# A change to a kernel

A Trainium2 kernel in raw Bass. Each change is traced through the code before it is run; then its result is given, and at the end why.

## The kernel

This version passes the check below. Parts that the changes do not touch are left out, as marked.

~~~python
from contextlib import ExitStack
import numpy as np
import concourse.bass as bass
from concourse import mybir
P = 128
F32 = mybir.dt.float32
BF16 = mybir.dt.bfloat16
I32 = mybir.dt.int32
U16 = mybir.dt.uint16
ALU = mybir.AluOpType
ACT = mybir.ActivationFunctionType
AX = mybir.AxisListType
HEADS, OUT_F = 4, 64
MIX_HEADS, DIM_HEAD = 4, 32
NEG_SLOPE, LN_EPS, DEN_EPS = 0.2, 1e-5, 1e-10
LOWEST = -3.0e38
TILES = 4
RING = 4
LISTS = 8
BODY = 5
def gps_layer(nc, x_in, src_in, dst_in, ew_in, gw_in, gas_in, gad_in, wqkv_in, wout_in, bout_in,
              wr_in, br_in, w1_in, b1_in, w2_in, b2_in, out):
    N, D = x_in.shape
    E = src_in.shape[0]
    NB = -(-N // P)
    REST = N - (NB - 1) * P
    HF = HEADS * OUT_F
    ROW = HF + HEADS
    QK = MIX_HEADS * DIM_HEAD
    ADV = HEADS + QK
    HW = ROW + ADV
    FF = w1_in.shape[1]
    FC = FF // P
    KC = D // P
    GE = TILES * P
    NG = -(-E // GE)
    EREST = E - (NG - 1) * GE
    PAD = GE - EREST
# ... lines 39 to 49 left out
    with ExitStack() as ctx:
        def sb(name, shape, dt=F32):
            return ctx.enter_context(nc.sbuf_tensor(name, shape, dt))
        def sem(name):
            return ctx.enter_context(nc.semaphore(name))
        ps = ctx.enter_context(nc.psum_tensor("ps", [P, 8, 512], F32))
        x = sb("x", [P, NB, D])
        acc = sb("acc", [P, NB, ROW])
        kq = sb("kq", [P, 2, NB * P])
        adv = sb("adv", [P, NB, ADV])
        wbig = sb("wbig", [P, KC, HW])
        wqk = sb("wqk", [P, KC, 2 * QK])
        wout = sb("wout", [P, D])
        w1 = sb("w1", [P, KC, FF])
        w2 = sb("w2", [P, FC, D])
        b1 = sb("b1", [P, FC])
        b1r = sb("b1r", [FC, P])
        b2b = sb("b2b", [P, D])
        wrb = sb("wrb", [P, D])
        brb = sb("brb", [P, 1])
        boutb = sb("boutb", [P, D])
        avec = sb("avec", [P, 2, HF])
        stats = sb("stats", [P, BODY, 6])
        mv = sb("mv", [P, NB, 2])
        rstd = sb("rstd", [P, NB])
        sd = sb("sd", [P, NB])
        eps = sb("eps", [P, 1])
        xn = sb("xn", [P, BODY, D])
        xnT = sb("xnT", [P, BODY, KC, P])
        hst = sb("hst", [P, BODY, ROW])
        iota = sb("iota", [P, P])
        ident = sb("ident", [P, P])
        part = sb("part", [P, 1])
        tri = sb("tri", [P, P])
        nodeid = sb("nodeid", [P, NB])
        blkbase = sb("blkbase", [P, NB])
# ... lines 86 to 90 left out
        dl = sb("dl", [NG, GE], I32)
        du = sb("du", [NG, GE], U16)
        dn = sb("dn", [NG, 8], I32)
        mm = sb("mm", [NG, 3], I32)
# ... lines 95 to 100 left out
        dcr = sb("dcr", [P, LISTS, TILES], I32)
        dmr = sb("dmr", [P, LISTS, TILES], I32)
        dlast = sb("dlast", [P, TILES], I32)
        dstb = sb("dstb", [P, LISTS, GE], U16)
        G = sb("G", [P, RING, TILES, ROW])
        free = G[:, :, :, :].rearrange("p q k c -> p (q k c)")
        aprod = free[:, 0:2 * KC * HF].rearrange("p (s c n) -> p s c n", s=2, c=KC)
        gsc = free[:, 0:BODY * D].rearrange("p (j n) -> p j n", j=BODY)
        ob = free[:, (BODY + 2) * D:(BODY + 6) * D].rearrange("p (j n) -> p j n", j=4)
        msg = sb("msg", [P, 2, TILES, ROW])
        oh = sb("oh", [P, 2, TILES, P])
        ohT = sb("ohT", [P, 2, GE], BF16)
# ... lines 113 to 116 left out
        Rsb = sb("Rsb", [P, 2])
        negR = sb("negR", [P, 2])
        Rlast = sb("Rlast", [P, NB])
        fsc = sb("fsc", [P, 2])
        fscM = sb("fscM", [P, 2])
# ... lines 122 to 127 stand in the diff
        rden = sb("rden", [P, 2, NB, HEADS])
        wtok = sb("wtok", [P, NB])
        wprod = sb("wprod", [P, D])
        wide = sb("wide", [P, NB * P])
        dm = wide[0:NG, 0:GE].bitcast(I32)
        parts = hst[:, 0:2, :]
        iotab = wide[:, :].rearrange("p (b n) -> p b n", b=NB)
        hT = wide[:, 0:2 * FC * P].rearrange("p (s c n) -> p s c n", s=2, c=FC)
        cnt = sb("cnt", [P, NB, 3])
        mw = sb("mw", [P, NB])
        rank = sb("rank", [P, NB])
        wrow = kq[:, 0, :]
# ... lines 140 to 146 stand in the diff
                     ).split():
            S[name] = sem("s_" + name if not name.startswith("s_") else name)
        s_x = [sem(f"ld_x{i}") for i in range(NB // BODY)]
        s_tab = [sem(f"s_tab{i}") for i in range(BODY)]
        s_list = [sem(f"s_list{i}") for i in range(LISTS)]
        s_g = [sem(f"gathered{i}") for i in range(RING)]
        s_out = [sem(f"s_out{i}") for i in range(4)]
# ... lines 154 to 162 stand in the diff
                        step(None, q)
                for g in range((LOOPS - 1) * LISTS, NG):
                    step(g, g % LISTS)
            return run
        numbers = iter(range(1000))
# ... lines 168 to 173 left out
        def load_ranges(eng, regs, cursor, slot):
            eng.load([r for k in range(2) for r in regs[slot + k]], meta[0:1, bass.ds(eng.snap(cursor, min_val=0, max_val=NG // 2 - 1) * 6, 6)])
            eng.reg_add(cursor, cursor, 1)
        def blocks_of(eng, regs, slot):
            return tuple(eng.snap(r, min_val=0, max_val=NB - 1) for r in regs[slot])
        @block.sync
# ... lines 180 to 189 stand in the diff
                    else:
# ... lines 191 to 205 stand in the diff
                sp.dma_start(low_d[:, :], dn[:, 6:7]).then_inc(S["dlst"], 16)
                sp.dma_start(dstm_d.rearrange("(g j) -> g j", j=GE), dm).then_inc(S["dlst"], 16)
                sp.wait_ge(S["const"], 3)
                sp.wait_ge(S["dlst"], 64)
                sp.dma_start(dstm_d[E:NG * GE].rearrange("(a j) -> a j", a=1), neg1[:, :]).then_inc(S["dlst"], 16)
                sp.dma_start(meta[:, :], meta_d.rearrange("(a g) c -> a (g c)", a=1)).then_inc(S["meta"], 16)
# ... lines 212 to 227 stand in the diff
                        sp.wait_ge(S["ohG"], m)
                        sp.sem_inc(S["sp_go"], 1)
                        sp.reg_add(m, m, 1)
                    r = sp.snap(row, min_val=0, max_val=NG - 2) if g is None else g
                    last = g == NG - 1
                    sp.dma_start(dstb[:, q, :], dstu_d[bass.ds(r, 1), :].to_broadcast([P, GE])).then_inc(s_list[q], 16)
                    sp.dma_start(dmr[:, q, :], dstm_d[bass.ds(r * GE, GE)].rearrange("(p k) -> p k", k=TILES)).then_inc(s_list[q], 16)
                    for tile, array in ((srcr, src_in), (wtr, ew_in), (dcr, dst_in)):
                        if last:
                            sp.dma_start(tile[0:PREST, q, :], array[full:E].rearrange("(p k) -> p k", k=TILES)).then_inc(s_list[q], 16)
                            sp.dma_start(tile[PREST:P, q, :], array[E - PAD:E].rearrange("(p k) -> p k", k=TILES)).then_inc(S["ld_pad"], 16)
# ... lines 239 to 245 stand in the diff
                sp.dma_start(wrow, w_d.rearrange("(a b) p -> a (b p)", a=1).to_broadcast([P, NB * P])).then_inc(S["wrow"], 16)
                for t in range(NB):
                    rows = P if t < NB - 1 else REST
                    sp.wait_ge(S["fo"], t + 1)
                    sp.dma_start(out[t * P:t * P + rows, :], ob[0:rows, t % 4, :]).then_inc(s_out[t % 4], 16)
# ... lines 251 to 253 left out
        def _(gp):
            gp.memset(x[:, NB - 1, :], 0.0).then_inc(S["const"], 1)
            gp.memset(dlast[:, :], -1).then_inc(S["const"], 1)
            gp.memset(neg1[:, :], -1).then_inc(S["const"], 1)
            gp.iota(iota[:, :], [[1, P]], base=0, channel_multiplier=0, allow_small_or_imprecise_dtypes=True).then_inc(S["const"], 1)
            gp.iota(part[:, :], [[0, 1]], base=0, channel_multiplier=1, allow_small_or_imprecise_dtypes=True).then_inc(S["const"], 1)
            gp.iota(nodeid[:, :], [[P, NB]], base=0, channel_multiplier=1, allow_small_or_imprecise_dtypes=True).then_inc(S["const"], 1)
            gp.iota(blkbase[:, :], [[P, NB]], base=0, channel_multiplier=0, allow_small_or_imprecise_dtypes=True).then_inc(S["const"], 1)
            gp.memset(eps[:, :], LN_EPS).then_inc(S["const"], 1)
            gp.memset(ones[:, :], 1.0).then_inc(S["const"], 1)
            gp.memset(zrow[:, :], 0.0).then_inc(S["const"], 1)
            gp.memset(zrow32[:, :], 0.0).then_inc(S["const"], 1)
            gp.memset(et[:, :, :], LOWEST).then_inc(S["const"], 1)
            gp.memset(Rlast[:, :], LOWEST).then_inc(S["const"], 1)
            gp.memset(fsc[:, :], 0.0).then_inc(S["const"], 1)
            gp.memset(ctxT[:, :], 0.0).then_inc(S["const"], 1)
            gp.memset(acc[:, :, :], 0.0).then_inc(S["accz"], 1)
            for name, c in dict(accM=1, pm=2, fM=1, finM=1, adG=1, ec1=1, ec2=1, ec3=1, e=1, T=2, rg=2, ex=3, B=3, nr=3, msg=3, ohG=3,
                                aggG=4, fG=4, finG=4, accG=5, ohTX=1, adX=1, ohX=1, aggX=1, accX=1, fX=1, finX=1).items():
# ... lines 273 to 278 stand in the diff
                gp.wait_ge(s_tab[j], 16 * (NB // BODY))
            n, lists = registers(gp, 4, 0)
            def step(g, q):
                if q == 0:
                    gp.reg_add(lists, lists, 16 * 5)
                if g == NG - 1:
                    gp.wait_ge(S["ld_pad"], 48)
                gp.wait_ge(s_list[q], lists)
                gp.sem_inc(S["gp_go"], 1)
                if g is None or g >= RING:
                    gp.wait_ge(S["msg"], n)
                    gp.sem_inc(S["gp_go"], 1)
                    gp.reg_add(n, n, 1)
                for k in range(TILES):
                    gp.indirect_dma_start(G[:, q % RING, k, :], None, htab, bass.IndirectOffsetOnAxis(ap=srcr[:, q, k:k + 1], axis=0)).then_inc(s_g[q % RING], 16)
            groups(step)(gp)
# ... lines 295 to 304 stand in the diff
                for kc in range(KC):
                    m = pe.matmul(ps[:, 2 + b, 0:HW], xnT[:, t % BODY, kc, :], wbig[:, kc, :], start=(kc == 0), stop=(kc == KC - 1))
                m.then_inc(S["h"], 1)
                if t >= 2:
                    pe.wait_ge(S["kq"], t - 1)
                for c in range(2):
                    for kc in range(KC):
                        m = pe.matmul(ps[:, 4 + b, c * P:(c + 1) * P], wqk[:, kc, (1 - c) * P:(2 - c) * P], xnT[:, t % BODY, kc, :],
                                      start=(kc == 0), stop=(kc == KC - 1))
                m.then_inc(S["kqm"], 1)
            for t in range(NB):
                pe.wait_ge(S["xn"], t + 1)
                if t >= 2:
                    pe.wait_ge(S["xT"], t - 1)
                for kc in range(KC):
                    m = pe.transpose(ps[:, t % 2, kc * P:(kc + 1) * P], xn[:, t % BODY, kc * P:(kc + 1) * P], ident[:, :])
                m.then_inc(S["tp"], 1)
# ... lines 322 to 349 stand in the diff
            pe.wait_ge(S["prep"], 1)
            pe.wait_ge(S["c2s"], 2)
            n, cursor, xa, xs, t = registers(pe, 4, 0, 1, 1, 0)
            regs = [registers(pe, 0, 0, 0) for _ in range(LISTS)]
            def add_dst(p, b, columns):
                for k in range(TILES):
                    for j in range(3):
                        m = pe.matmul(ps[:, p, 4 * k:4 * k + 4], ohT[:, columns, k:GE:TILES], ad3[:, bass.ds(b, 1), j, :].rearrange("p a h -> p (a h)"),
                                      start=False, stop=False, skip_group_check=True)
                return m
            def expand(q, ready):
# ... lines 361 to 364 left out
                pe.matmul(ps[:, p, 0:16], zrow[:, 0:P], zrow[:, 0:16], start=True, stop=False, skip_group_check=True)
# ... lines 366 to 372 left out
            def turn(q, ready):
                pe.wait_ge(S["e"], ready)
                pe.transpose(ps[0:1, 2, 0:P], rm[:, q % 2:q % 2 + 1], ident[:, :]).then_inc(S["T"], 1)
            def spread(q, ready):
# ... lines 377 to 379 left out
                pe.matmul(ps[:, 5, 0:1], ones[:, :], rg[:, q % 2:q % 2 + 1], start=True, stop=True).then_inc(S["B"], 1)
# ... lines 381 to 406 left out
            def step(g, q):
                sums(q, lambda: spread(q + 1, n) if g is None or g + 1 < NG else None)
                if g is None or g + 2 < NG:
                    turn(q + 2, n)
                if g is None or g + 3 < NG:
                    expand((q + 3) % LISTS, n)
                pe.reg_add(n, n, 1)
# ... lines 414 to 430 left out
            def down(t):
# ... lines 432 to 434 left out
                for c in range(FC):
                    m = pe.matmul(ps[:, 4 + t % 3, 0:D], hT[:, t % 2, c, :], w2[:, c, :], start=(c == 0), stop=(c == FC - 1))
                m.then_inc(S["y"], 1)
            turn_tokens(0)
            for t in range(NB + 1):
# ... lines 440 to 445 left out
                if t == WT_AT:
                    pe.wait_ge(S["wt"], NB)
                    pe.transpose(ps[0:NB, 7, 0:P], wtok[:, :], ident[:, :]).then_inc(S["wtT"], 1)
        @block.scalar
        def _(act):
            act.wait_ge(S["const"], 16)
            def deviation(base, n, mvs):
                act.wait_ge(S["mv"], mvs)
                act.activation(sd[:, base:base + n], mv[:, base:base + n, 1:2].rearrange("p a b -> p (a b)"), ACT.Sqrt, bias=eps[:, 0:1]).then_inc(S["sd"], 1)
            def evacuate_kq(t):
                act.wait_ge(S["kqm"], t + 1)
# ... lines 457 to 464 stand in the diff
                act.activation(xnT[:, t % BODY, :, :], ps[:, t % 2, 0:D].rearrange("p (c n) -> p c n", c=KC), ACT.Copy).then_inc(S["xT"], 1)
# ... lines 466 to 478 stand in the diff
            n, n3, n5, cursor, x_, xm = registers(act, 4, 3, 5, 0, 1, 1)
            regs = [registers(act, 0, 0, 0) for _ in range(LISTS)]
            def rescale(f, p, b, done, count, fdone):
                act.sem_inc(S["act_go"], 1)
                act.activation(f[:, p:p + 1], Rlast[:, bass.ds(b, 1)], ACT.Exp, bias=negR[:, p:p + 1]).then_inc(S[done], 1)
                act.wait_ge(S[done], count)
                act.sem_inc(S["act_go"], 1)
                act.activation(Rlast[:, bass.ds(b, 1)], Rsb[:, p:p + 1], ACT.Copy).then_inc(S[fdone], 1)
            def step(g, q):
                p = q % 2
                if q % 2 == 0:
                    load_ranges(act, regs, cursor, q)
                first, start, last = blocks_of(act, regs, q)
                act.wait_ge(S["B"], n)
                act.activation(negR[:, p:p + 1], ps[:, 5, 0:1], ACT.Copy, scale=-1.0).then_inc(S["nr"], 1)
                act.activation(Rsb[:, p:p + 1], ps[:, 5, 0:1], ACT.Copy).then_inc(S["nr"], 1)
                act.wait_ge(S["aggG"], n3)
                act.wait_ge(S["nr"], nr2)
                act.activation(msg[:, p, :, HF:ROW], et[:, p, 0:16].rearrange("p (k h) -> p k h", k=TILES), ACT.Exp, bias=negR[:, p:p + 1]).then_inc(S["ex"], 1)
                act.wait_ge(S["accG"], n)
                act.wait_ge(S["finG"], n)
                act.wait_ge(S["finM"], xm)
                act.sem_inc(S["act_go"], 1)
                with act.If(start < last):
                    with act.Fori(start, last) as b:
                        act.wait_ge(S["accX"], x_)
                        act.wait_ge(S["finX"], x_)
                        act.reg_add(x_, x_, 1)
                        rescale(fsc, p, b, "fX", x_, "finX")
                with act.If(first < start):
                    act.reg_add(xm, xm, 1)
                    rescale(fscM, p, first, "fM", xm, "finM")
                act.wait_ge(S["accX"], x_)
                act.wait_ge(S["finX"], x_)
                act.wait_ge(S["finM"], xm)
                rescale(fsc, p, last, "fG", n5, "finG")
                for r, by in ((n, 1), (n3, 1), (n5, 1), (nr2, 2)):
                    act.reg_add(r, r, by)
# ... lines 517 to 521 left out
            act.activation(Fin[:, :], Rlast[:, :], ACT.Exp, bias=negR[:, (NG - 1) % 2:(NG - 1) % 2 + 1]).then_inc(S["den"], 1)
            deviation(0, BODY, NB + BODY)
            def take_tokens(t):
# ... lines 525 to 527 left out
                act.activation(xnT[:, t % BODY, :, :], ps[:, t % 2, 0:D].rearrange("p (c n) -> p c n", c=KC), ACT.Copy).then_inc(S["x2T"], 1)
            take_tokens(0)
            for t in range(NB):
# ... lines 531 to 535 left out
                for c in range(FC):
                    m = act.activation(hT[:, t % 2, c, :], ps[:, 2 + c // 4, (c % 4) * P:(c % 4 + 1) * P], ACT.Gelu_apprx_tanh, bias=b1[:, c:c + 1])
                m.then_inc(S["g1"], 1)
                if t == BODY - 3:
                    deviation(BODY, NB - BODY, 2 * NB)
                if t == WT_AT:
                    act.wait_ge(S["wtT"], 1)
                    act.activation(wtT[:, :], ps[0:NB, 7, 0:P], ACT.Copy).then_inc(S["wtt"], 1)
        @block.vector
# ... lines 545 to 578 stand in the diff
                dve.wait_ge(S["st"], st0 + n)
                for j in range(n):
                    dve.bn_aggr(mv[:, base + j, :], stats[:, j, :]).then_inc(S["mv"], 1)
            def invert(base, n, k):
                dve.wait_ge(S["sd"], k)
                dve.reciprocal(rstd[:, base:base + n], sd[:, base:base + n]).then_inc(S["rstd"], 1)
                dve.wait_ge(S["rstd"], k)
            def normed(t):
                return dve.tensor_scalar(xn[:, t % BODY, :], x[:, t, :], mv[:, t, 0:1], rstd[:, t:t + 1], ALU.subtract, ALU.mult)
            def evacuate_h(t):
                dve.wait_ge(S["h"], t + 1)
                if t >= BODY:
# ... lines 591 to 609 stand in the diff
            dve.tensor_tensor(adr[:, :, 0, :], adv[:, :, 0:HEADS], ad3[:, :, 0, :], ALU.subtract).then_inc(S["acp"], 1)
            dve.wait_ge(S["acp"], 2)
            dve.tensor_copy(ad3[:, :, 1, :], adr[:, :, 0, :]).then_inc(S["acp"], 1)
            dve.wait_ge(S["acp"], 3)
# ... lines 614 to 644 stand in the diff
                if q % 2 == 0:
                    load_ranges(dve, regs, cursor, q)
                if q == 0:
                    dve.reg_add(lists, lists, 16 * 5)
                first, _, last = blocks_of(dve, regs, q)
                dve.wait_ge(s_list[q], lists)
                dve.wait_ge(S["adG"], ready)
                dve.sem_inc(S["dve_go"], 1)
                with dve.If(first < last):
                    with dve.Fori(first, last) as b:
                        dve.wait_ge(S["adX"], xc)
                        dve.sem_inc(S["dve_go"], 1)
# ... lines 657 to 659 left out
            def logits(q, ready, g=None):
# ... lines 661 to 668 left out
                dve.tensor_tensor(e16, ps[:, p, 0:16].rearrange("p (k h) -> p k h", k=TILES), G[:, q % RING, :, HF:ROW], ALU.add).then_inc(S["ec1"], 1)
                dve.wait_ge(S["ec1"], ready)
                dve.scalar_tensor_tensor(out=et[:, p, 0:16], in0=et[:, p, 0:16], scalar=NEG_SLOPE, in1=et[:, p, 0:16], op0=ALU.mult, op1=ALU.max).then_inc(S["ec2"], 1)
                dve.wait_ge(S["ec2"], ready)
                dve.tensor_tensor(e16, e16, wtr[:, q, :].unsqueeze(2).to_broadcast([P, TILES, HEADS]), ALU.mult).then_inc(S["ec3"], 1)
                dve.wait_ge(S["ec3"], ready)
                dve.tensor_reduce(rm[:, p:p + 1], et[:, p, 0:16], AX.X, ALU.max).then_inc(S["e"], 1)
            def group_max(q, ready):
                dve.wait_ge(S["T"], ready)
                before = LOWEST if ready == 3 else rg[:, (q + 1) % 2:(q + 1) % 2 + 1]
                dve.tensor_scalar(rj[:, :], ps[0:1, 2, 0:P], before, LOWEST, ALU.max, ALU.max, accum_out=rg[:, q % 2:q % 2 + 1]).then_inc(S["rg"], 1)
            def messages(q):
# ... lines 681 to 683 left out
                dve.tensor_tensor(msg[:, p, :, 0:HF].rearrange("p k (h o) -> p k h o", h=HEADS),
                                  G[:, q % RING, :, 0:HF].rearrange("p k (h o) -> p k h o", h=HEADS), ex, ALU.mult).then_inc(S["msg"], 1)
            def add_block(b, factor, sums, done):
                a = acc[:, bass.ds(b, 1), :].rearrange("p a c -> p (a c)")
                dve.scalar_tensor_tensor(out=a, in0=a, scalar=factor, in1=sums, op0=ALU.mult, op1=ALU.add).then_inc(S[done], 1)
            def one_hot(g, q, b, done):
                d = dlast[:, :] if g == NG - 1 else dcr[:, q, :]
                dve.tensor_tensor(oh[:, q % 2, :, :], iotab[:, bass.ds(b, 1), :].to_broadcast([P, TILES, P]), d.unsqueeze(2).to_broadcast([P, TILES, P]), ALU.is_equal).then_inc(S[done], 1)
            def add_last(q):
# ... lines 693 to 697 left out
                dve.sem_inc(S["dve_go"], 1)
                with dve.If(first < start):
                    dve.reg_add(xm, xm, 1)
                    dve.wait_ge(S["fM"], xm)
                    dve.sem_inc(S["dve_go"], 1)
                    before = dve.snap(n, min_val=5, max_val=NG + 4) - 5
                    for half in range(2):
                        dve.tensor_scalar(parts[:, half, :], total, mask[:, half, bass.ds(before, 1)], None, ALU.mult).then_inc(S["pm"], 1)
                    dve.reg_add(masked, masked, 2)
                    dve.wait_ge(S["pm"], masked)
                    dve.sem_inc(S["dve_go"], 1)
                    add_block(first, fscM[:, p:p + 1], parts[:, 0, :], "accM")
                    dve.wait_ge(S["accM"], xm)
                    dve.sem_inc(S["dve_go"], 1)
# ... lines 712 to 714 left out
            def visit(g, q):
                _, start, last = blocks_of(dve, regs, q)
                with dve.If(start < last):
# ... lines 718 to 720 left out
                    if g != 0:
                        dve.wait_ge(S["accG"], t)
                        dve.sem_inc(S["dve_go"], 1)
                    with dve.Fori(start, last) as b:
# ... lines 725 to 729 left out
                        dve.sem_inc(S["dve_go"], 1)
# ... lines 731 to 734 left out
                with dve.Else():
                    dve.tensor_tensor(oh[:, q % 2, :, :], iota[:, :].unsqueeze(1).to_broadcast([P, TILES, P]),
                                      dmr[:, q, :].unsqueeze(2).to_broadcast([P, TILES, P]), ALU.is_equal).then_inc(S["ohG"], 1)
# ... lines 738 to 747 left out
            def step(g, q):
                messages(q)
                visit(g, q)
                if g is None or g + 2 < NG:
                    logits((q + 2) % LISTS, n, g if g is None else g + 2)
                if g is None or g + 3 < NG:
                    columns((q + 3) % LISTS, n)
                dve.reg_add(n, n, 1)
# ... lines 756 to 763 left out
            dve.tensor_tensor(rden[:, 0, :, :], acc[:, 0:NB, HF:ROW], fb, ALU.mult).then_inc(S["gs"], 1)
            dve.wait_ge(S["gs"], 1)
            dve.tensor_scalar(rden[:, 1, :, :], rden[:, 0, :, :], DEN_EPS, None, ALU.add).then_inc(S["gs"], 1)
# ... lines 767 to 769 left out
            dve.tensor_tensor(rden[:, 1, :, :], rden[:, 0, :, :], fb, ALU.mult).then_inc(S["gs"], 1)
            dve.wait_ge(S["gs"], 4)
            def add_graph(i):
                for j in range(BODY):
                    t = i * BODY + j
                    r = rden[:, 1, t, :].unsqueeze(2).to_broadcast([P, HEADS, OUT_F])
                    dve.tensor_tensor(gsc[:, j, :].rearrange("p (h o) -> p h o", h=HEADS), acc[:, t, 0:HF].rearrange("p (h o) -> p h o", h=HEADS), r, ALU.mult).then_inc(S["x1"], 1)
                dve.wait_ge(S["x1"], 2 * BODY * i + BODY)
                for j in range(BODY):
                    t = i * BODY + j
                    dve.tensor_tensor(x[:, t, :], x[:, t, :], gsc[:, j, :], ALU.add).then_inc(S["x1"], 1)
                dve.wait_ge(S["x1"], 2 * BODY * (i + 1))
                statistics(i * BODY, BODY, NB + i * BODY)
            def norm_tokens(t):
                dve.tensor_scalar(acc[:, t, 0:D], x[:, t, :], mv[:, t, 0:1], rstd[:, t:t + 1], ALU.subtract, ALU.mult).then_inc(S["xn2"], 1)
# ... lines 785 to 810 left out
            def rank_tokens(t):
                wt = wtok[:, t:t + 1]
                lo, hi = t * P, min((t + 1) * P, N)
# ... lines 814 to 829 left out
                dve.scalar_tensor_tensor(out=ob[:, t % 4, :], in0=acc[:, t, 0:D], scalar=mw[:, t:t + 1], in1=x[:, t, :], op0=ALU.mult, op1=ALU.add).then_inc(S["fo"], 1)
# ... lines 831 to 861 left out
~~~

## The check

Each version is built for the chip and then run in the instruction-level simulator with its race detector on. The run must end, and the outputs must be finite and agree with the reference within bounds. A version can fail by a data race, a semaphore race, a deadlock, NaN or inf, wrong values, a read of memory that it has not written, or a refusal by the build. The simulator fills memory that was never written with NaN and refuses most reads of bytes that still belong to an earlier tile.

## Change 1, to the kernel above

~~~diff
--- before.py
+++ after.py
@@ -122,6 +122,8 @@
         Fin = sb("Fin", [P, NB])
         kmax = sb("kmax", [P, 2])
         ksum = sb("ksum", [P, 2])
+        ksums = sb("ksums", [P, NB // BODY])
+        kmaxs = sb("kmaxs", [P, NB // BODY])
         ekt = sb("ekt", [P, BODY, P])
         ctxT = sb("ctxT", [P, P])
         C2 = sb("C2", [P, D])
@@ -140,7 +142,7 @@
         junk = kq[:, 1, :]
         wtT = sb("wtT", [NB, P])
         S = {}
-        for name in ("const sp_go gp_go dve_go act_go sd ld_bo ld_w ld_bc ld_avec avs wbig st mv rstd xn tp xT h hst adv kqm kq xb "
+        for name in ("const kz ld_wv iobp kmx sp_go gp_go dve_go act_go sd ld_bo ld_w ld_bc ld_avec avs wbig st mv rstd xn tp xT h hst adv kqm kq xb "
                      "ld_dl dlp dlst meta ld_last ld_pad prep km ke ks ekT ek ctx ctxs c2 c2s mixm mix "
                      "e ec1 ec2 ec3 T rg B R nr ex msg agg0 ohTG ohTX adG adX ohG ohX aggG aggX accG accX accM pm fG fX fM finM finG finX iob "
                      "den gs x1 wt wtT wtt wst wrow cnt rk x2 xn2 t2 x2T h1 g1 y yb fo acp accz "
@@ -154,9 +156,9 @@
         WT_AT = 6
         DLP = 12
         block = ctx.enter_context(nc.Block())
-        def groups(step):
+        def groups(step, peeled=True):
             def run(eng):
-                for q in range(LISTS):
+                for q in range(LISTS if peeled else 0):
                     step(q, q)
                 with eng.Fori(1, LOOPS - 1):
                     for q in range(LISTS):
@@ -180,10 +182,7 @@
         def _(sp):
             with nc.allow_non_contiguous_dma(reason="weights, edge columns"):
                 full = (NG - 1) * GE
-                sp.dma_start(dl[0:NG - 1, :], dst_in[0:full].rearrange("(g j) -> g j", j=GE)).then_inc(S["ld_dl"], 16)
-                sp.dma_start(dl[NG - 1:NG, 0:EREST], dst_in[full:E].rearrange("(g j) -> g j", g=1)).then_inc(S["ld_dl"], 16)
-                sp.dma_start(dl[NG - 1:NG, EREST:GE], dst_in[E - PAD:E].rearrange("(g j) -> g j", g=1)).then_inc(S["ld_dl"], 16)
-                for i in range(NB // BODY):
+                def load_tokens(i):
                     lo = i * BODY
                     if i < NB // BODY - 1:
                         sp.dma_start(x[:, lo:lo + BODY, :], x_in[lo * P:(lo + BODY) * P, :].rearrange("(b p) c -> p b c", p=P)).then_inc(s_x[i], 16)
@@ -191,15 +190,22 @@
                         sp.dma_start(x[:, lo:NB - 1, :], x_in[lo * P:(NB - 1) * P, :].rearrange("(b p) c -> p b c", p=P)).then_inc(s_x[i], 16)
                         sp.wait_ge(S["const"], 1)
                         sp.dma_start(x[0:REST, NB - 1, :], x_in[(NB - 1) * P:N, :]).then_inc(s_x[i], 16)
-                    if i == 0:
-                        for kc in range(KC):
-                            sp.dma_start(wbig[:, kc, 0:HF].rearrange("k (h o) -> k h o", h=HEADS),
-                                         gw_in[:, kc * P:(kc + 1) * P, :].rearrange("h k o -> k h o")).then_inc(S["ld_w"], 16)
-                            sp.dma_start(wbig[:, kc, HW - QK:HW], wqkv_in[kc * P:(kc + 1) * P, 2 * QK:3 * QK]).then_inc(S["ld_w"], 16)
-                            sp.dma_start(wqk[:, kc, :], wqkv_in[kc * P:(kc + 1) * P, 0:2 * QK]).then_inc(S["ld_w"], 16)
-                        sp.dma_start(avec[:, 0, :], gas_in.rearrange("(a h) o b -> a (h o b)", a=1).to_broadcast([P, HF])).then_inc(S["ld_avec"], 16)
-                        sp.dma_start(avec[:, 1, :], gad_in.rearrange("(a h) o b -> a (h o b)", a=1).to_broadcast([P, HF])).then_inc(S["ld_avec"], 16)
-                        sp.dma_start(boutb[:, :], bout_in.rearrange("(a d) -> a d", a=1).to_broadcast([P, D])).then_inc(S["ld_bo"], 16)
+                load_tokens(0)
+                for kc in range(KC):
+                    sp.dma_start(wbig[:, kc, 0:HF].rearrange("k (h o) -> k h o", h=HEADS),
+                                 gw_in[:, kc * P:(kc + 1) * P, :].rearrange("h k o -> k h o")).then_inc(S["ld_w"], 16)
+                for which, array in enumerate((gas_in, gad_in)):
+                    sp.dma_start(avec[:, which, :], array.rearrange("(a h) o b -> a (h o b)", a=1).to_broadcast([P, HF])).then_inc(S["ld_avec"], 16)
+                for kc in range(KC):
+                    sp.dma_start(wbig[:, kc, HW - QK:HW], wqkv_in[kc * P:(kc + 1) * P, 2 * QK:3 * QK]).then_inc(S["ld_wv"], 16)
+                    sp.dma_start(wqk[:, kc, :], wqkv_in[kc * P:(kc + 1) * P, 0:2 * QK]).then_inc(S["ld_wv"], 16)
+                load_tokens(1)
+                sp.dma_start(boutb[:, :], bout_in.rearrange("(a d) -> a d", a=1).to_broadcast([P, D])).then_inc(S["ld_bo"], 16)
+                sp.dma_start(dl[0:NG - 1, :], dst_in[0:full].rearrange("(g j) -> g j", j=GE)).then_inc(S["ld_dl"], 16)
+                sp.dma_start(dl[NG - 1:NG, 0:EREST], dst_in[full:E].rearrange("(g j) -> g j", g=1)).then_inc(S["ld_dl"], 16)
+                sp.dma_start(dl[NG - 1:NG, EREST:GE], dst_in[E - PAD:E].rearrange("(g j) -> g j", g=1)).then_inc(S["ld_dl"], 16)
+                for i in range(2, NB // BODY):
+                    load_tokens(i)
                 sp.wait_ge(S["dlp"], DLP)
                 sp.dma_start(dstu_d[:, :], du[:, :]).then_inc(S["dlst"], 16)
                 sp.dma_start(meta_d[:, :], mm[:, :]).then_inc(S["dlst"], 16)
@@ -212,16 +218,9 @@
                 sp.dma_start(low[:, :], low_d.rearrange("(a g) c -> a (g c)", a=1).to_broadcast([P, NG])).then_inc(S["meta"], 16)
                 sp.wait_ge(S["dlst"], 80)
                 sp.dma_start(dlast[0:PREST, :], dst_in[full:E].rearrange("(p k) -> p k", k=TILES)).then_inc(S["ld_last"], 16)
-                for t in range(NB):
+                def store_rows(t):
                     sp.wait_ge(S["hst"], t + 1)
                     sp.dma_start(htab[t * P:(t + 1) * P, :], hst[:, t % BODY, :]).then_inc(s_tab[t % BODY], 16)
-                sp.dma_start(wout[:, :], wout_in).then_inc(S["ld_bc"], 16)
-                sp.dma_start(w1[:, :, :], w1_in.rearrange("(c k) f -> k c f", k=P)).then_inc(S["ld_bc"], 16)
-                sp.dma_start(w2[:, :, :], w2_in.rearrange("(c k) f -> k c f", k=P)).then_inc(S["ld_bc"], 16)
-                sp.dma_start(b1r[:, :], b1_in.rearrange("(c k) -> c k", k=P)).then_inc(S["ld_bc"], 16)
-                sp.dma_start(b2b[:, :], b2_in.rearrange("(a d) -> a d", a=1).to_broadcast([P, D])).then_inc(S["ld_bc"], 16)
-                sp.dma_start(wrb[:, :], wr_in.rearrange("d (a b) -> a (d b)", a=1).to_broadcast([P, D])).then_inc(S["ld_bc"], 16)
-                sp.dma_start(brb[:, :], br_in.rearrange("(a b) -> a b", a=1).to_broadcast([P, 1])).then_inc(S["ld_bc"], 16)
                 m, row = registers(sp, 4, 0)
                 def step(g, q):
                     if g is None or g >= LISTS:
@@ -239,7 +238,20 @@
                         else:
                             sp.dma_start(tile[:, q, :], array[bass.ds(r * GE, GE)].rearrange("(p k) -> p k", k=TILES)).then_inc(s_list[q], 16)
                     sp.reg_add(row, row, 1)
-                groups(step)(sp)
+                loads = [(wout[:, :], wout_in),
+                         (b2b[:, :], b2_in.rearrange("(a d) -> a d", a=1).to_broadcast([P, D])),
+                         (wrb[:, :], wr_in.rearrange("d (a b) -> a (d b)", a=1).to_broadcast([P, D])),
+                         (brb[:, :], br_in.rearrange("(a b) -> a b", a=1).to_broadcast([P, 1])),
+                         (b1r[:, :], b1_in.rearrange("(c k) -> c k", k=P))]
+                loads += [(w1[:, c, :], w1_in[c * P:(c + 1) * P, :]) for c in range(KC)]
+                loads += [(w2[:, c:c + 4, :], w2_in[c * P:(c + 4) * P, :].rearrange("(c k) f -> k c f", k=P)) for c in range(0, FC, 4)]
+                for t in range(NB):
+                    store_rows(t)
+                    if 2 <= t < 2 + len(loads):
+                        sp.dma_start(loads[t - 2][0], loads[t - 2][1]).then_inc(S["ld_bc"], 16)
+                    if NB - LISTS - 2 <= t < NB - 2:
+                        step(t - (NB - LISTS - 2), t - (NB - LISTS - 2))
+                groups(step, peeled=False)(sp)
                 sp.wait_ge(S["wtt"], 1)
                 sp.dma_start(w_d[:, :], wtT[:, :]).then_inc(S["wst"], 16)
                 sp.wait_ge(S["wst"], 16)
@@ -273,6 +285,9 @@
                 gp.sem_inc(S[name], c)
             gp.wait_ge(S["ld_bo"], 16)
             for t in range(NB):
+                if t == NB - BODY:
+                    gp.wait_ge(S["dlst"], 80)
+                    gp.tensor_tensor(iotab, iota[:, :].unsqueeze(1).to_broadcast([P, NB, P]), blkbase[:, :].unsqueeze(2).to_broadcast([P, NB, P]), ALU.add).then_inc(S["iobp"], 1)
                 gp.wait_ge(S["xn"], t + 1)
                 gp.tensor_tensor(x[:, t, :], x[:, t, :], boutb[:, :], ALU.add).then_inc(S["xb"], 1)
             for j in range(BODY):
@@ -295,10 +310,12 @@
         @block.tensor
         def _(pe):
             pe.wait_ge(S["const"], 16)
-            pe.wait_ge(S["ld_w"], 32 * 3)
-            pe.wait_ge(S["wbig"], 1)
             def project(t):
                 b = t % 2
+                if t == 0:
+                    pe.wait_ge(S["ld_w"], 32)
+                    pe.wait_ge(S["ld_wv"], 64)
+                    pe.wait_ge(S["wbig"], 1)
                 pe.wait_ge(S["xT"], t + 1)
                 if t >= 2:
                     pe.wait_ge(S["adv"], t - 1)
@@ -322,28 +339,30 @@
                 if t:
                     project(t - 1)
             project(NB - 1)
-            for t in range(NB + 1):
+            for t in range(NB + 2):
                 if t < NB:
-                    if t == 0:
-                        pe.wait_ge(S["ke"], 2)
-                    if t >= 2:
-                        pe.wait_ge(S["ek"], t - 1)
-                    pe.transpose(ps[:, t % 2, 0:P], kq[:, 0, t * P:(t + 1) * P], ident[:, :]).then_inc(S["ekT"], 1)
-                if t:
-                    u = t - 1
+                    pe.wait_ge(S["ke"], 1 + t // BODY)
+                    if t == NB - 1:
+                        pe.wait_ge(S["kz"], 1)
+                    if t >= 4:
+                        pe.wait_ge(S["ek"], t - 3)
+                    elif t >= 2:
+                        pe.wait_ge(S["adv"], NB)
+                    pe.transpose(ps[:, t % 4, 0:P], kq[:, 0, t * P:(t + 1) * P], ident[:, :]).then_inc(S["ekT"], 1)
+                if t >= 2:
+                    u = t - 2
                     pe.wait_ge(S["ek"], u + 1)
                     if u == 0:
                         pe.wait_ge(S["adv"], NB)
                     pe.matmul(ps[:, 6, 0:P], adv[:, u, HEADS:ADV], ekt[:, u % BODY, :], start=(u == 0), stop=(u == NB - 1)).then_inc(S["ctx"], 1)
             pe.wait_ge(S["ctxs"], MIX_HEADS)
-            pe.wait_ge(S["ld_bc"], 16 * 7)
+            pe.wait_ge(S["ld_bc"], 16 * 9)
             pe.matmul(ps[:, 7, 0:D], ctxT[:, :], wout[:, :], start=True, stop=True).then_inc(S["c2"], 1)
             pe.wait_ge(S["c2s"], 1)
             for t in range(NB):
-                if t >= 2:
-                    pe.wait_ge(S["mix"], t - 1)
-                pe.matmul(ps[:, 2 + t % 2, 0:D], kq[:, 1, t * P:(t + 1) * P], C2[:, :], start=True, stop=True).then_inc(S["mixm"], 1)
-            pe.wait_ge(S["kq"], NB)
+                if t >= BODY:
+                    pe.wait_ge(S["mix"], t - BODY + 1)
+                pe.matmul(ps[:, t % BODY, 0:D], kq[:, 1, t * P:(t + 1) * P], C2[:, :], start=True, stop=True).then_inc(S["mixm"], 1)
             pe.transpose(ps[:, 5, 0:FC], b1r[:, :], ident[0:FC, 0:FC]).then_inc(S["c2"], 1)
             pe.wait_ge(S["meta"], 32)
             pe.wait_ge(S["mix"], NB)
@@ -457,8 +476,10 @@
                 act.activation(kq[:, :, t * P:(t + 1) * P], ps[:, 4 + t % 2, 0:2 * P].rearrange("p (c n) -> p c n", c=2), ACT.Copy).then_inc(S["kq"], 1)
             deviation(0, BODY, BODY)
             for t in range(NB):
-                if t % BODY == 2 and t + BODY < NB:
-                    deviation(t - 2 + BODY, BODY, t - 2 + 2 * BODY)
+                if t == 1:
+                    deviation(BODY, BODY, 2 * BODY)
+                if t % BODY == 4 and t + BODY + 1 < NB:
+                    deviation(t + 1 + BODY, BODY, t + 1 + 2 * BODY)
                 act.wait_ge(S["tp"], t + 1)
                 if t >= BODY:
                     act.wait_ge(S["kqm"], t - BODY + 1)
@@ -466,13 +487,19 @@
                 if t:
                     evacuate_kq(t - 1)
             evacuate_kq(NB - 1)
+            def exponentiate(i):
+                lo, hi = i * BODY * P, min((i + 1) * BODY * P, N)
+                act.activation(kq[:, 0, lo:hi], kq[:, 0, lo:hi], ACT.Exp, bias=kmax[:, 1:2], accum_out=ksums[:, i:i + 1]).then_inc(S["ke"], 1)
             act.wait_ge(S["km"], 2)
-            act.activation(kq[:, 0, 0:N], kq[:, 0, 0:N], ACT.Exp, bias=kmax[:, 1:2], accum_out=ksum[:, 0:1]).then_inc(S["ke"], 1)
+            exponentiate(0)
+            exponentiate(1)
             for t in range(NB):
+                if t % BODY == 0 and t // BODY + 2 < NB // BODY:
+                    exponentiate(t // BODY + 2)
                 act.wait_ge(S["ekT"], t + 1)
                 if t >= BODY:
                     act.wait_ge(S["ctx"], t - BODY + 1)
-                act.activation(ekt[:, t % BODY, :], ps[:, t % 2, 0:P], ACT.Copy).then_inc(S["ek"], 1)
+                act.activation(ekt[:, t % BODY, :], ps[:, t % 4, 0:P], ACT.Copy).then_inc(S["ek"], 1)
             act.wait_ge(S["c2"], 2)
             act.activation(b1[:, :], ps[:, 5, 0:FC], ACT.Copy).then_inc(S["c2s"], 1)
             act.wait_ge(S["meta"], 32)
@@ -545,34 +572,7 @@
         def _(dve):
             dve.wait_ge(S["const"], 15)
             dve.tensor_scalar(ident[:, :], iota[:, :], part[:, 0:1], None, ALU.is_equal).then_inc(S["const"], 1)
-            dve.tensor_scalar(tri[:, :], iota[:, :], part[:, 0:1], None, ALU.is_lt).then_inc(S["fo"], 0) if False else dve.tensor_scalar(tri[:, :], iota[:, :], part[:, 0:1], None, ALU.is_lt)
-            dve.wait_ge(S["ld_dl"], 48)
-            dlp = 0
-            for op, arguments in (
-                    (dve.tensor_copy, (du[:, :], dl[:, :])),
-                    (dve.tensor_scalar, (dm, dl[:, :], P - 1, None, ALU.bitwise_and)),
-                    (dve.tensor_reduce, (dn[:, 0:1], dl[:, :], AX.X, ALU.min)),
-                    (dve.tensor_reduce, (dn[:, 1:2], dl[:, :], AX.X, ALU.max)),
-                    (dve.tensor_scalar, (mm[:, 0:1], dn[:, 0:1], 7, None, ALU.arith_shift_right)),
-                    (dve.tensor_scalar, (mm[:, 2:3], dn[:, 1:2], 7, None, ALU.arith_shift_right)),
-                    (dve.tensor_scalar, (dn[:, 6:7], dn[:, 0:1], P - 1, None, ALU.bitwise_and)),
-                    (dve.tensor_tensor, (dn[:, 2:3], dn[:, 1:2], dn[:, 0:1], ALU.subtract)),
-                    (dve.tensor_tensor, (dn[:, 3:4], mm[:, 2:3], mm[:, 0:1], ALU.subtract)),
-                    (dve.tensor_scalar, (dn[:, 4:5], dn[:, 2:3], float(P - 1), None, ALU.is_gt)),
-                    (dve.tensor_tensor, (dn[:, 5:6], dn[:, 4:5], dn[:, 3:4], ALU.mult)),
-                    (dve.tensor_tensor, (mm[:, 1:2], mm[:, 2:3], dn[:, 5:6], ALU.subtract))):
-                if dlp:
-                    dve.wait_ge(S["dlp"], dlp)
-                op(*arguments).then_inc(S["dlp"], 1)
-                dlp += 1
-            dve.wait_ge(S["ld_avec"], 32)
-            dve.wait_ge(S["ld_w"], 32 * 3)
-            for s in range(2):
-                dve.tensor_tensor(aprod[:, s, :, :], wbig[:, :, 0:HF], avec[:, s:s + 1, :].to_broadcast([P, KC, HF]), ALU.mult).then_inc(S["avs"], 1)
-            dve.wait_ge(S["avs"], 2)
-            for s in range(2):
-                m = dve.tensor_reduce(wbig[:, :, HF + s * HEADS:HF + (s + 1) * HEADS], aprod[:, s, :, :].rearrange("p c (h o) -> p c h o", h=HEADS), AX.X, ALU.add)
-            m.then_inc(S["wbig"], 1)
+            dve.tensor_scalar(tri[:, :], iota[:, :], part[:, 0:1], None, ALU.is_lt)
             def statistics(base, n, st0):
                 for j in range(n):
                     dve.bn_stats(stats[:, j, :], x[:, base + j, :]).then_inc(S["st"], 1)
@@ -591,19 +591,65 @@
                     dve.wait_ge(s_tab[t % BODY], 16 * (t // BODY))
                 dve.tensor_copy(hst[:, t % BODY, :], ps[:, 2 + t % 2, 0:ROW]).then_inc(S["hst"], 1)
                 dve.tensor_copy(adv[:, t, :], ps[:, 2 + t % 2, ROW:HW]).then_inc(S["adv"], 1)
-            for i in range(NB // BODY):
-                dve.wait_ge(s_x[i], 16 if i < NB // BODY - 1 else 32)
-                statistics(i * BODY, BODY, i * BODY)
-                invert(i * BODY, BODY, i + 1)
-                for j in range(BODY):
-                    t = i * BODY + j
-                    if t >= BODY:
-                        dve.wait_ge(S["tp"], t - BODY + 1)
-                    normed(t).then_inc(S["xn"], 1)
-                    if t >= 3:
-                        evacuate_h(t - 3)
-            for t in range(NB - 3, NB):
+            dve.wait_ge(s_x[0], 16)
+            statistics(0, BODY, 0)
+            invert(0, BODY, 1)
+            for t in range(BODY):
+                normed(t).then_inc(S["xn"], 1)
+            dve.wait_ge(S["ld_avec"], 32)
+            dve.wait_ge(S["ld_w"], 32)
+            for s in range(2):
+                dve.tensor_tensor(aprod[:, s, :, :], wbig[:, :, 0:HF], avec[:, s:s + 1, :].to_broadcast([P, KC, HF]), ALU.mult).then_inc(S["avs"], 1)
+            dve.wait_ge(S["avs"], 2)
+            for s in range(2):
+                m = dve.tensor_reduce(wbig[:, :, HF + s * HEADS:HF + (s + 1) * HEADS], aprod[:, s, :, :].rearrange("p c (h o) -> p c h o", h=HEADS), AX.X, ALU.add)
+            m.then_inc(S["wbig"], 1)
+            def one_block_statistics(t):
+                if t % BODY == 0:
+                    dve.wait_ge(s_x[t // BODY], 16 if t < NB - BODY else 32)
+                    dve.wait_ge(S["mv"], t)
+                dve.bn_stats(stats[:, t % BODY, :], x[:, t, :]).then_inc(S["st"], 1)
+                if t % BODY == BODY - 1:
+                    dve.wait_ge(S["st"], t + 1)
+                    for j in range(BODY):
+                        dve.bn_aggr(mv[:, t + 1 - BODY + j, :], stats[:, j, :]).then_inc(S["mv"], 1)
+            for t in range(BODY, 2 * BODY):
+                one_block_statistics(t)
+            invert(BODY, BODY, 2)
+            for t in range(NB):
+                i, j = t // BODY, t % BODY
+                if i + 2 < NB // BODY:
+                    for k in ((0, 1), (2,), (3,), (4,), ())[j]:
+                        one_block_statistics((i + 2) * BODY + k)
+                    if j == BODY - 1:
+                        invert((i + 2) * BODY, BODY, i + 3)
+                if t == 0:
+                    dve.wait_ge(S["ld_dl"], 48)
+                    dlp = 0
+                    for op, arguments in (
+                            (dve.tensor_copy, (du[:, :], dl[:, :])),
+                            (dve.tensor_scalar, (dm, dl[:, :], P - 1, None, ALU.bitwise_and)),
+                            (dve.tensor_reduce, (dn[:, 0:1], dl[:, :], AX.X, ALU.min)),
+                            (dve.tensor_reduce, (dn[:, 1:2], dl[:, :], AX.X, ALU.max)),
+                            (dve.tensor_scalar, (mm[:, 0:1], dn[:, 0:1], 7, None, ALU.arith_shift_right)),
+                            (dve.tensor_scalar, (mm[:, 2:3], dn[:, 1:2], 7, None, ALU.arith_shift_right)),
+                            (dve.tensor_scalar, (dn[:, 6:7], dn[:, 0:1], P - 1, None, ALU.bitwise_and)),
+                            (dve.tensor_tensor, (dn[:, 2:3], dn[:, 1:2], dn[:, 0:1], ALU.subtract)),
+                            (dve.tensor_tensor, (dn[:, 3:4], mm[:, 2:3], mm[:, 0:1], ALU.subtract)),
+                            (dve.tensor_scalar, (dn[:, 4:5], dn[:, 2:3], float(P - 1), None, ALU.is_gt)),
+                            (dve.tensor_tensor, (dn[:, 5:6], dn[:, 4:5], dn[:, 3:4], ALU.mult)),
+                            (dve.tensor_tensor, (mm[:, 1:2], mm[:, 2:3], dn[:, 5:6], ALU.subtract))):
+                        if dlp:
+                            dve.wait_ge(S["dlp"], dlp)
+                        op(*arguments).then_inc(S["dlp"], 1)
+                        dlp += 1
                 evacuate_h(t)
+                if t + BODY < NB:
+                    dve.wait_ge(S["tp"], t + 1)
+                    normed(t + BODY).then_inc(S["xn"], 1)
+                if j == BODY - 1:
+                    dve.wait_ge(S["kq"], t + 1)
+                    dve.tensor_reduce(kmaxs[:, i:i + 1], kq[:, 0, i * BODY * P:min((t + 1) * P, N)], AX.X, ALU.max).then_inc(S["kmx"], 1)
             dve.wait_ge(S["adv"], NB)
             dve.tensor_copy(ad3[:, :, 0, :], adv[:, :, 0:HEADS]).then_inc(S["acp"], 1)
             dve.wait_ge(S["acp"], 1)
@@ -614,31 +660,32 @@
             dve.tensor_tensor(adr[:, :, 1, :], adr[:, :, 0, :], ad3[:, :, 1, :], ALU.subtract).then_inc(S["acp"], 1)
             dve.wait_ge(S["acp"], 4)
             dve.tensor_copy(ad3[:, :, 2, :], adr[:, :, 1, :]).then_inc(S["prep"], 1)
-            dve.wait_ge(S["kq"], NB)
-            dve.tensor_reduce(kmax[:, 0:1], kq[:, 0, 0:N], AX.X, ALU.max).then_inc(S["km"], 1)
+            dve.wait_ge(S["kmx"], NB // BODY)
+            dve.tensor_reduce(kmax[:, 0:1], kmaxs[:, :], AX.X, ALU.max).then_inc(S["km"], 1)
             dve.wait_ge(S["km"], 1)
             dve.tensor_scalar(kmax[:, 1:2], kmax[:, 0:1], -1.0, None, ALU.mult).then_inc(S["km"], 1)
-            dve.memset(kq[:, 0, N:NB * P], 0.0).then_inc(S["ke"], 1)
-            dve.wait_ge(S["ke"], 2)
+            dve.memset(kq[:, 0, N:NB * P], 0.0).then_inc(S["kz"], 1)
+            dve.wait_ge(S["ke"], NB // BODY)
+            dve.tensor_reduce(ksum[:, 0:1], ksums[:, :], AX.X, ALU.add).then_inc(S["ks"], 1)
+            dve.wait_ge(S["ks"], 1)
             dve.reciprocal(ksum[:, 1:2], ksum[:, 0:1]).then_inc(S["ks"], 1)
             dve.wait_ge(S["ctx"], NB)
             for h in range(MIX_HEADS):
                 s = slice(h * DIM_HEAD, (h + 1) * DIM_HEAD)
                 dve.tensor_copy(ctxT[s, s], ps[s, 6, s]).then_inc(S["ctxs"], 1)
             dve.wait_ge(S["c2"], 1)
-            dve.wait_ge(S["ks"], 1)
+            dve.wait_ge(S["ks"], 2)
             dve.tensor_scalar(C2[:, :], ps[:, 7, 0:D], ksum[:, 1:2], float(DIM_HEAD) ** -0.5, ALU.mult, ALU.mult).then_inc(S["c2s"], 1)
             dve.wait_ge(S["xb"], NB)
             for t in range(NB):
                 dve.wait_ge(S["mixm"], t + 1)
-                dve.tensor_tensor(x[:, t, :], ps[:, 2 + t % 2, 0:D], x[:, t, :], ALU.add).then_inc(S["mix"], 1)
+                dve.tensor_tensor(x[:, t, :], ps[:, t % BODY, 0:D], x[:, t, :], ALU.add).then_inc(S["mix"], 1)
             dve.wait_ge(S["meta"], 32)
             dve.wait_ge(S["accz"], 1)
-            dve.tensor_tensor(iotab, iota[:, :].unsqueeze(1).to_broadcast([P, NB, P]), blkbase[:, :].unsqueeze(2).to_broadcast([P, NB, P]), ALU.add).then_inc(S["iob"], 1)
-            dve.wait_ge(S["iob"], 1)
+            dve.wait_ge(S["iobp"], 1)
             dve.tensor_scalar(mask[:, 0, :], low[:, :], part[:, 0:1], None, ALU.is_le).then_inc(S["iob"], 1)
             dve.tensor_scalar(mask[:, 1, :], low[:, :], part[:, 0:1], None, ALU.is_gt).then_inc(S["iob"], 1)
-            dve.wait_ge(S["iob"], 3)
+            dve.wait_ge(S["iob"], 2)
             n, cursor, lists, rows, xc, xv, t, xm, masked = registers(dve, 4, 0, 0, 0, 1, 1, 0, 1, 2)
             regs = [registers(dve, 0, 0, 0) for _ in range(LISTS)]
             def columns(q, ready):
~~~

### Trace

1. Inventory, in diff order.
   - New tiles `ksums`, `kmaxs`; new semaphores `kz`, `ld_wv`, `iobp`, `kmx`; `groups` gets `peeled`.
   - SP: x load 0 first, then weights split over `ld_w` and `ld_wv`; `dl` loads later; `ld_bc` loads and the first 8 list steps interleaved with `htab` stores.
   - Pool: `iotab` is now built there.
   - PE: the weight waits move into `project(0)`; the ek transposes use banks 0-3 with lag 2; mix uses banks 0-4; the `kq` wait is removed.
   - ACT: deviations retimed; Exp done in chunks.
   - DVE: statistics pipelined two groups ahead, the dlp chain at t=0, partial maxima and sums, `iob` counts 2.

2. Sizes. NB is not printed, but it is divided by BODY=5; NB=20 serves as the trial value. `ld_bc` needs 9 loads: 5 + KC + FC/4. With KC=2 and FC=8 that is 5+2+2=9. They are issued at t=2..10, so NB must be at least 11. Bank indexing `2 + c // 4` agrees with FC=8. The two tiles add a few bytes per partition.

3. Weight counts. `ld_w` receives KC=2 gw loads, 32. `ld_wv` receives 4 loads, 64. `avec` gets 32. DVE waits on 32 of `ld_w` and writes `wbig` columns 256..263; the QK load writes HW-QK=264 onward, so they are disjoint. PE's `project(0)` waits on 32, 64 and `wbig` 1, and the earlier transposes touch only `xn` and `ident`, covered by `xn` and `const` 16.

4. Does the SP queue block itself? Before `dlp` 12 it issues all x loads and `dl`; the only wait is `const` 1, from Pool's first memset. DVE reaches the chain at t=0 after needing `s_x[0]`, `s_x[1]`, `s_x[2]`, all issued without `dlp`. Then `store_rows(0)` needs `hst` 1, written after the chain. DVE at t=5 needs `s_tab[0]`>=16, supplied by `store_rows(0)`. No cycle.

5. List steps on SP. They run at t=10..17 with g=0..7, which take no `ohG` wait. `dstu_d` and `dstm_d` were complete at `dlst` 80. `row` advances 8 times, and `groups(step, peeled=False)` continues from loop 1. The gather side still sees 5 increments of 16 per slot.

6. Statistics, by hand. `statistics(0,5,0)` gives `st` 5, `mv` 5. Blocks 5..9: wait `mv` 5 protects `stats`, `st` 10, then `mv` 10. `invert(5,5,2)` needs `sd` 2; ACT gives it at its t=1, after only `tp` 1, available from `xn` 1. Group 2: blocks 10,11 at t=0, 12, 13, 14 at t=3, `mv` 15. DVE t=4 needs `sd` 3; ACT t=4 issues it after `evacuate_kq(2)`, needing `project(2)` and `adv` 1. Already there. Group 3: `mv` 20 at t=8; ACT t=9 issues `sd` 4, DVE t=9 consumes it. ACT t=14 tests 20<20, false. The last group waits `s_x` 32.

7. Main loop, DVE t: `evacuate_h(t)` needs PE iteration t+1, hence `xn` t+2, produced at DVE t-3 or in the prologue. `normed(t+5)` waits `tp` t+1 before overwriting the slot. Its `rstd` group was inverted at the previous j=4. At t=19, `h` 20 comes from the trailing `project(19)`.

8. Partial maxima: t=4 waits `kq` 5, which ACT posts in iteration 5. That iteration needs `tp` 6, from `xn` 6 written at DVE t=0, and ACT's t=4 deviation on `mv` 15, already reached. At t=19 the trailing `evacuate_kq(19)` suffices. `kmx` reaches 4 and the final reduce waits on 4; columns stop at N.

9. Exp chunks. ACT waits `km` 2; chunks 0 and 1, then chunk 2 at t=0 and chunk 3 at t=5. `ke` has a single writer, rising to 4. PE block t waits `ke` 1+t//5; the last also waits `kz` 1 for the pad columns. Chunk 3 stops at N and the memset starts at N. The sum waits `ke` 4, `ks` 1 orders the reciprocal, `ks` 2 orders C2. The chunked sum is the same set of terms.

10. Banks 0-3 in the ek loop. Banks 0,1 at t=0,1: last reader is ACT's `xnT` copy, earlier in ACT's strict FIFO than `ke` 1. Banks 2,3 at t=2,3: read by DVE's `hst` and `adv` copies; `pe.wait_ge(S["adv"], NB)` covers both, since `hst` is issued first on the FIFO queue and `adv` follows. Block t>=4 waits `ek` t-3, exactly block t-4. Context: u=t-2 waits `ek` u+1; iteration 21 does u=19 with stop. `ekt` slot: ACT t=5 waits `ctx` 1, given at PE iteration 2. Bank 6 holds one accumulation group alone; the Trainium skill's PSUM page says `first_mm` clears only its own bank, so the transposes in banks 0-3 leave it intact.

11. Mix on banks 0-4. Does bank 4 still hold a pending `kq` evacuation once the `kq` wait is gone? DVE waited `kq` 20 at t=19, and PE waits `c2s` 1. ACT's `c2s` increment needs `c2` 2, which PE issues after the mix loop, so the 1 is DVE's. That chain also covers `kq[:,1]` and bank 5 for the b1r transpose. Banks 0-3: PE passed `ek` 20. Reuse: t=5 waits `mix` 1, t=19 waits `mix` 15, block 14 read.

12. `iotab` on Pool. `wide` holds `dm`; its store is among the five `dlst` increments, and Pool waits for all 80. `iota` and `blkbase` were written by Pool; DVE waited `const` 15, then posted `xn`, on which Pool waited for earlier tokens. All operands are SBUF, fp32 add, legal there. It sits after `xb` 15 and blocks nothing SP needs. DVE waits `iobp` 1 before the loops; masks do not read `iotab`, and `iob` now counts 2. Any other wait on `iob` would be in lines left out.

13. `x` in place: Pool adds `boutb` to block t only after `xn` t+1; bn_stats of that block is older still. `aprod` lies in `G`; its reads precede `wbig`, hence `h`, `hst`, `s_tab`, and only then gathers.

14. Weighing: no fault was met. The riskiest new access is mix writing bank 4 without a direct `kq` wait, closed by `dve.wait_ge(S["kq"], t + 1)` through `c2s`. Next is Pool's write over `dm`, closed by `gp.wait_ge(S["dlst"], 80)`. What remains open is the value of NB and the unprinted lines. The forecast is a pass.

Verdict before the run: it passes the check (chance of passing: 85 in 100).

### Result

The version passed the check.

## Why change 1 passed

A near version read memory that it had not written, or went out of bounds:

~~~text
RuntimeError: Attempt to read data for sbuf tensor mv (id: 23) accessed memory that's uninitialized
~~~

From that version to this one:

~~~diff
--- before.py
+++ after.py
@@ -477,6 +477,8 @@
             deviation(0, BODY, BODY)
             for t in range(NB):
-                if t % BODY == 3 and t + BODY - 3 < NB:
-                    deviation(t - 3 + BODY, BODY, t - 3 + 2 * BODY)
+                if t == 1:
+                    deviation(BODY, BODY, 2 * BODY)
+                if t % BODY == 4 and t + BODY + 1 < NB:
+                    deviation(t + 1 + BODY, BODY, t + 1 + 2 * BODY)
                 act.wait_ge(S["tp"], t + 1)
                 if t >= BODY:
@@ -612,11 +614,14 @@
                     for j in range(BODY):
                         dve.bn_aggr(mv[:, t + 1 - BODY + j, :], stats[:, j, :]).then_inc(S["mv"], 1)
+            for t in range(BODY, 2 * BODY):
+                one_block_statistics(t)
+            invert(BODY, BODY, 2)
             for t in range(NB):
                 i, j = t // BODY, t % BODY
-                if i + 1 < NB // BODY:
+                if i + 2 < NB // BODY:
                     for k in ((0, 1), (2,), (3,), (4,), ())[j]:
-                        one_block_statistics((i + 1) * BODY + k)
+                        one_block_statistics((i + 2) * BODY + k)
                     if j == BODY - 1:
-                        invert((i + 1) * BODY, BODY, i + 2)
+                        invert((i + 2) * BODY, BODY, i + 3)
                 if t == 0:
                     dve.wait_ge(S["ld_dl"], 48)
~~~

The place most easily broken is `normed(t + BODY)`, which at DVE t=0 already reads `mv[:, 5, 0:1]` and `rstd[:, 5:6]`. In this version the loop `for t in range(BODY, 2 * BODY)` brings `mv` to 10 and `invert(BODY, BODY, 2)` waits for `sd` 2 and `rstd` 2 before the main loop begins. Inside the loop the statistics run two groups ahead. Group 2 is aggregated at t=3 and inverted at t=4, before `normed(10)` at t=5. Group 3 follows at t=8 and t=9, before `normed(15)` at t=10 (NB taken as 20). ACT supplies the matching `sd` increments at its t=1, 4 and 9.

The near version computed group `i + 1` inside the loop, so block 5's `bn_aggr` came at t=3 and its inversion at t=4, while `normed(5)` ran at t=0. That is a read before any write of those `mv` columns. The message names `mv` as the uninitialized tensor. It does not name the reading instruction, so `normed(5)` is the likely one; the only other printed reader of those columns at this stage, `deviation`, waits on the `mv` count.

The deciding rule is the checker's, stated by the message: bytes must be written before they are read. The order itself comes from the code.

On a chip. No chip run of this version is shown, and a pass in the simulator leaves that open.

The trace in hindsight. The forecast was right. Step 6 decided it: it counted `mv` 10 and `invert(5,5,2)` ahead of the loop and followed groups 2 and 3. It did not name block 5's reader. Step 7 is false in "whose `rstd` group was inverted at the previous j=4": for t=0 to 4 the group is 1, inverted before the loop, and that is the very point where the near version failed. Step 7 is also false in "produced at DVE t-3": `xn` t+2 is block t+1, normed at DVE t-4, as step 8 uses for t=4. NB=20 and KC=2 were trial values from step 2. In the simulator, the pass settles the open doubt over the unprinted `iob` waits, but not the value of NB.

To carry over. When a software pipeline's consumer runs a whole group ahead, as `normed(t + BODY)` does here, check at the first trip that the statistics it reads were already aggregated and inverted before the loop, not later in the same group.
